# A change to a kernel

A Trainium2 kernel in raw Bass. Each change is traced through the code before it is run; then its result is given, and at the end why.

## The inputs

From the reference program:

~~~python
kernel_name = 'mk_gnn_resnorm_d4_gnn_r32_4dd994'
~~~

The reference program's inputs, by name, type and shape:

~~~text
x: float32 [3125, 64]
src: int32 [103125]
dst: int32 [103125]
edge_attr_3: float32 [103125, 3]
edge_attr_64: float32 [103125, 64]
L0_gnn_W: float32 [64, 128]
L0_gnn_attn_l: float32 [2, 64]
L0_gnn_attn_r: float32 [2, 64]
L0_gnn_bn_gamma: float32 [64]
L0_gnn_bn_beta: float32 [64]
L1_gnn_W_fc: float32 [256, 64]
L1_gnn_mu: float32 [4, 3]
L1_gnn_inv_sigma: float32 [4, 3]
L1_gnn_bias: float32 [64]
L3_gnn_W: float32 [64, 64]
L3_gnn_att_src: float32 [64]
L3_gnn_att_dst: float32 [64]
L3_gnn_bias: float32 [64]
~~~

## The kernel

This version passes the check below. Parts that the changes do not touch are left out, as marked.

~~~python
from contextlib import ExitStack
import concourse.bass as bass
from concourse import mybir
F32 = mybir.dt.float32
I32 = mybir.dt.int32
I16 = mybir.dt.int16
BF16 = mybir.dt.bfloat16
ALU = mybir.AluOpType
ACT = mybir.ActivationFunctionType
AX = mybir.AxisListType.X
N = 3125
E = 103125
D = 64
P = 128
J = 810
EP = P * J
NP = 125
NK = N // NP
G = 18
U = 5
NG = J // G
IT = NG // U
BIG = 1e37
EPS = 1e-5
SLOPE = 0.2
ROWW = [132, 256, 64, 66]
UNITS = [2, 4, 1, 1]
CORRW = [132, 64, 64, 66]
CH = [65, 64, 64, 65]
CHUNKS = [(0, 8), (8, 16), (16, 21), (21, 25)]
C = [0, 2, 4, 4]
GP = [G - c for c in C]
AHEAD = [0, 1, 1, 2]
LOTS = 5
LB = NK // LOTS
DVE_LOTS = [0, 3, 4, 4]
DRING = 5
class Step:
    def __init__(self, eng, sem):
        self.eng, self.sem, self.total, self.local, self.it, self.per = eng, sem, 0, 0, None, 0
    def link(self, ins):
        ins.then_inc(self.sem, 1)
        self.local += 1
        if self.it is None:
            self.total, self.local = self.total + 1, 0
            self.eng.wait_ge(self.sem, self.total)
        else:
            self.eng.wait_ge(self.sem, self.it * self.per + (self.total + self.local))
    def enter(self, it, per):
        self.it, self.per, self.local = it, per, 0
    def leave(self, iterations):
        assert self.local == self.per, (self.local, self.per)
        self.total += iterations * self.per
        self.it, self.local = None, 0
def gnn(nc, x, src, src_t, dst, attr3, attr64, w0, attn_l, attn_r, gamma, beta,
        w1, mu, inv_sigma, bias1, w3, att_src, att_dst, bias3, out):
    with ExitStack() as ctx:
        def sb(name, shape, dt=F32):
            return ctx.enter_context(nc.sbuf_tensor(name, shape, dt))
        def dram(name, shape, dt=F32):
            return nc.dram_tensor(name, shape, dt, kind="Internal").ap()
        def sem(name):
            return ctx.enter_context(nc.semaphore(name))
        dst_rows = dram("dst_rows", [P, J])
        start_tab = dram("start_tab", [N + 1, 1], I32)
        er_tab = dram("er_tab", [N, 2])
        er_edges = dram("er_edges", [EP + N, 2])
        x_tab = [x] + [dram(f"x_tab{l}", [N, D]) for l in (1, 2, 3)]
        run_tab = [dram(f"run_tab{l}", [EP + 1, ROWW[l]]) for l in range(4)]
        ring_big = sb("ring_big", [P, U * G * 65 + 2 * G * D])
        ring = ring_big[:, 0:U * G * 65].rearrange("p (s j f) -> p s j f", s=U, j=G)
        prod = ring_big[:, U * G * 65:].rearrange("p (h j f) -> p h j f", h=2, j=G)
        corr = ring_big[0:NP, 0:NK * 132]
        proj_t = ring_big[:, NK * 256:NK * 256 + 8 * NP].rearrange("p (b n) -> p b n", b=2)
        wz = sb("wz", [P, 4, 65 * (G + 1)])
        pseudo = wz[:, :, :].rearrange("p a c -> p (a c)")[:, 0:3 * J].rearrange("p (j d) -> p j d", d=3)
        before_loops = ring_big[:, U * G * 65:]
        dst_f = before_loops[:, 0:J + 1]
        prod_tail = ring_big[:, NK * 256 + 8 * NP:NK * 256 + 8 * NP + 4 * D]
        attb = before_loops[:, J + 1:J + 1 + 6 * P].rearrange("p (v c) -> p v c", v=6)
        dec_run = sb("dec_run", [P, 4, 65 * (G + 1)])
        dec = dec_run[:, 0:2, :]
        run = dec_run[:, 2:4, :]
        squares = dec_run[:, :, :].rearrange("p a c -> p (a c)")[:, 0:6 * J].rearrange(
            "p (b d j) -> p b d j", b=2, d=3)
        RROW = 2 * G * 132
        rows_big = sb("rows_big", [P, max(RROW + U * G * D, 2 * G * 256)])
        bond = rows_big[:, RROW:RROW + U * G * D].rearrange("p (s c) -> p s c", s=U)
        drows = rows_big[0:NP, 0:DRING * J].rearrange("p (s c) -> p s c", s=DRING)
        def hot(l, i):
            n = LB * C[l] * P // 2
            if l == 1:
                space, o = (before_loops, i * n) if i < 3 else (rows_big, 2 * G * 256 + (i - 3) * n)
            else:
                space, o = rows_big, 2400 + i * n
            return space[0:NP, o:o + n].bitcast(BF16).rearrange("p (b e) -> p b e", b=LB)
        ends = rows_big[0:NP, 0:NK * 256]
        er_mx = sb("er_mx", [P, 2 * J + 2 * (J + 1)])
        er = er_mx[:, 0:2 * J].rearrange("p (h j) -> p h j", h=2)
        mx = er_mx[:, 2 * J:]
        mxv = mx[:, :].rearrange("p (h j) -> p h j", h=2)
        er_raw = mx[:, 0:2 * J].rearrange("p (j h) -> p j h", h=2)
        neg = sb("neg", [P, J])
        keep = sb("keep", [P, J])
        gauss = sb("gauss", [P, 4, J])
        dot = sb("dot", [P, 2, G])
        def spare(l):
            return er_mx[0:NP, :] if l == 1 else gauss[0:NP, :, :].rearrange("p k j -> p (k j)")
        def split(l):
            return spare(l)[:, 0:NK * 96].bitcast(BF16).rearrange("p (k t f) -> p k t f", k=NK, t=3)
        def srow16(l, slot):
            n = C[l] * 65
            o = NK * 96 + slot % U % 2 * n
            return spare(l)[:, o:o + n].bitcast(I16).rearrange("p (c e) -> p c e", c=C[l])[:, :, 0:P]
        def srow32(l):
            if l == 1:
                return spare(1)[:, NK * 96 + 2 * C[1] * 65:NK * 96 + 2 * C[1] * 65 + C[1] * P].bitcast(I32)
            return er[0:NP, 1, 0:C[l] * P].bitcast(I32)
        logit = sb("logit", [P, 2, G])
        wexp_in = sb("wexp_in", [P, U, 2, 2, G])
        wexp = sb("wexp", [P, U, 2, 2, G])
        idx = sb("idx", [P, U, G], I32)
        dst_i = sb("dst_i", [P, J + 1], I32)
        nxt_i = sb("nxt_i", [P, 1], I32)
        nxt_f = sb("nxt_f", [P, 1])
        flags = sb("flags", [P, 8])
        sel = sb("sel", [P, N])
        ident = sb("ident", [P, P])
        ones = sb("ones", [P, P])
        diag = sb("diag", [P, 2, P])
        last_row = sb("last_row", [P, P])
        pass_b = sb("pass_b", [P, P])
        negpass_b = sb("negpass_b", [P, P])
        xs = sb("xs", [NP, NK, D])
        xw = sb("xw", [NP, NK, D])
        xt = sb("xt", [NP, NK, D])
        nid = sb("nid", [NP, NK])
        cross = sb("cross", [NP, NK])
        below = sb("below", [NP, NK])
        start_i = sb("start_i", [NP, NK], I32)
        next_i = sb("next_i", [NP, NK], I32)
        bound_i = sb("bound_i", [NP, NK], I32)
        startf = sb("startf", [NP, NK])
        nextf = sb("nextf", [NP, NK])
        has = sb("has", [NP, NK])
        norm = sb("norm", [NP, NK])
        end_i = sb("end_i", [NP, NK], I32)
        put_i = sb("put_i", [NP, NK], I32)
        negc = sb("negc", [NP, NK])
        nege = sb("nege", [NP, NK])
        small = sb("small", [NP, 3, 2, NK])
        er_n = sb("er_n", [NP, NK, 2])
        er_first = sb("er_first", [P, 2])
        total_i = sb("total_i", [1, 1], I32)
        w03 = sb("w03", [D, 192])
        wst0 = sb("wst0", [P, D])
        wst0h = sb("wst0h", [P, D])
        w1a = sb("w1a", [D, 4 * D])
        wst1 = sb("wst1", [P, 2, D])
        w1t = sb("w1t", [D, 4, D])
        w0t = sb("w0t", [P, D])
        w3t = sb("w3t", [D, D])
        att0 = sb("att0", [P, 2])
        att3 = sb("att3", [D, 2])
        vecs = sb("vecs", [P, 6, D])
        feat_b = sb("feat_b", [NP, 4, D])
        mu_b = sb("mu_b", [P, 12])
        inv_b = sb("inv_b", [P, 12])
        mi_b = sb("mi_b", [P, 12])
        carry_t = sb("carry_t", [P, 4, P + 1])
        mc = sb("mc", [P, 2, P + 1])
        cexp_in = sb("cexp_in", [P, 2, 2, P])
        cexp = sb("cexp", [P, 2, 2, P])
        tail_s = sb("tail_s", [P, 2, P])
        carry = sb("carry", [P, 256])
        st = sb("st", [NP, 12, NK])
        bn = sb("bn", [NP, 3, D])
        parts = prod_tail[0:NP, :].rearrange("p (c f) -> p c f", f=D)
        eps = sb("eps", [P, 1])
        zero = sb("zero", [P, 1])
        nexp_in = sb("nexp_in", [NP, 3, 2, NK])
        nexp = sb("nexp", [NP, 3, 2, NK])
        loop_logit = sb("loop_logit", [NP, NK])
        pt = [ctx.enter_context(nc.psum_tensor(f"pt{i}", [P, 512], F32)) for i in range(2)]
        pa = [ctx.enter_context(nc.psum_tensor(f"pa{i}", [P, 512], F32)) for i in range(4)]
        pb = [ctx.enter_context(nc.psum_tensor(f"pb{i}", [P, 512], F32)) for i in range(2)]
        dve_step = sem("dve_step")
        preset, dst_loaded, w_loaded, x_loaded, attr3_loaded = (sem(n) for n in (
            "preset", "dst_loaded", "w_loaded", "x_loaded", "attr3_loaded"))
        iota_done, total_ready, ident_ready = sem("iota_done"), sem("total_ready"), sem("ident_ready")
        dstf_ready, dst_stored, cross_ready = sem("dstf_ready"), sem("dst_stored"), sem("cross_ready")
        drow = [sem(f"drow{i}") for i in range(DRING)]
        drow_used, starts_ready, starts_stored, next_loaded, put_ready = (sem(n) for n in (
            "drow_used", "starts_ready", "starts_stored", "next_loaded", "put_ready"))
        zero_ready, zeroed, diag_ready, rows_bcast = (sem(n) for n in (
            "zero_ready", "zeroed", "diag_ready", "rows_bcast"))
        wt_psum, wt_copied, att_ready, vec_psum, vec_ready = (sem(n) for n in (
            "wt_psum", "wt_copied", "att_ready", "vec_psum", "vec_ready"))
        gauss_in, gauss_sq, gauss_sum, gauss_ready = (sem(n) for n in (
            "gauss_in", "gauss_sq", "gauss_sum", "gauss_ready"))
        ern_ready, ern_stored, er_first_in, er_put, er_loaded = (sem(n) for n in (
            "ern_ready", "ern_stored", "er_first_in", "er_put", "er_loaded"))
        x_ready, x_stored, sel_ready, negc_psum = (sem(n) for n in (
            "x_ready", "x_stored", "sel_ready", "negc_psum"))
        idx_loaded = [sem(f"idx_loaded{s}") for s in range(U)]
        gathered = [sem(f"gathered{s}") for s in range(U)]
        bond_loaded = [sem(f"bond_loaded{s}") for s in range(U)]
        slot_free = [sem(f"slot_free{l}") for l in range(4)]
        logits_ready = {l: sem(f"logits_ready{l}") for l in (0, 3)}
        w_ready = {l: sem(f"w_ready{l}") for l in (0, 3)}
        dec_ready = [sem(f"dec_ready{l}") for l in range(4)]
        scanned = [sem(f"scanned{l}") for l in range(4)]
        rows_copied = [sem(f"rows_copied{l}") for l in range(4)]
        row_free = [[sem(f"row_free{l}_{r}") for r in range(2)] for l in range(4)]
        tail_ready, tails_t, exp_in, exp_ready, carry_scanned, carry_back, carry_ready = (sem(n) for n in (
            "tail_ready", "tails_t", "exp_in", "exp_ready", "carry_scanned", "carry_back", "carry_ready"))
        corr_psum, corr_copied = sem("corr_psum"), sem("corr_copied")
        ends_in = [sem(f"ends_in{c}") for c in range(len(CHUNKS))]
        proj_read = sem("proj_read")
        agg_ready, agg_t, agg_tc, proj_done, stat_ready, stat_sum, sqrt_in, sqrt_out = (sem(n) for n in (
            "agg_ready", "agg_t", "agg_tc", "proj_done", "stat_ready", "stat_sum", "sqrt_in", "sqrt_out"))
        out_stored = sem("out_stored")
        split_ready = {l: sem(f"split_ready{l}") for l in (1, 2, 3)}
        srow_loaded = {l: sem(f"srow_loaded{l}") for l in (1, 2, 3)}
        srow_ready = {l: sem(f"srow_ready{l}") for l in (1, 2, 3)}
        hot_ready = {l: sem(f"hot_ready{l}") for l in (1, 2, 3)}
        hot_diff = {l: sem(f"hot_diff{l}") for l in (1, 2, 3)}
        hot_made = {l: sem(f"hot_made{l}") for l in (1, 2, 3)}
        hot_used = {l: sem(f"hot_used{l}") for l in (1, 2, 3)}
        filled = {l: sem(f"filled{l}") for l in (1, 2, 3)}
        assert NG == U * IT and J == G * NG
        def wz3(k, ch=65):
            return wz[:, k, :].rearrange("p (f j) -> p f j", f=65)[:, 0:ch, :]
        def dec3(k, ch=65):
            return dec[:, k, :].rearrange("p (f j) -> p f j", f=65)[:, 0:ch, :]
        def run3(k, ch=65):
            return run[:, k, :].rearrange("p (f j) -> p f j", f=65)[:, 0:ch, :]
        def row_slot(l, r):
            w = ROWW[l]
            return rows_big[:, r * G * w:(r + 1) * G * w].rearrange("p (j c) -> p j c", c=w)
        def run_store(l, g):
            return run_tab[l][0:EP, :].rearrange("(p j) c -> p j c", j=J)[:, bass.ds(g * G, G), :]
        def bank_blocks(l):
            per = 512 // CORRW[l]
            return [(b, min(b + per, NK)) for b in range(0, NK, per)]
        def chunk_of(k):
            return next(c for c, (b0, b1) in enumerate(CHUNKS) if b0 <= k < b1)
        ROUNDS = [sum(len(bank_blocks(m)) for m in range(l)) for l in range(5)]
        NPROJ = [1, 2, 0, 1]
        PROJ_READS = [0, len(CHUNKS), 2 * len(CHUNKS), 2 * len(CHUNKS)]
        SOFT = (0, 3)
# ... lines 252 to 261 left out
        COPIES = [2, 1, 1, 2]
        CREDIT = [4, 2, 1, 2]
        ROW_USES = [(0, 3), (0, 2), (1, 3), (1, 2), (2, 3)]
        def fetch_bank(c):
            return (pa + pb)[c]
        def rows_in(l):
            return 16 * (IT * sum(GP[:l]) + GP[l])
        def agg_of(l):
            if l == 1:
                return ends[:, :].rearrange("p (k c) -> p k c", k=NK)
            w = 128 if l == 0 else 64
            return wz[0:NP, :, :].rearrange("p a c -> p (a c)")[:, 0:NK * w].rearrange("p (k c) -> p k c", k=NK)
        block = ctx.enter_context(nc.Block())
        @block.sync
        def _(sp):
            def load_indices(l, g, s):
                sp.wait_ge(slot_free[l], g + 1)
                sp.dma_start(idx[:, s, :], src.rearrange("(p j) -> p j", j=J)[:, bass.ds(g * G, G)]
                             ).then_inc(idx_loaded[s], 16)
                if l == 0:
                    sp.dma_start(bond[:, s, :],
                                 attr64.rearrange("(p j) f -> p (j f)", j=J)[:, bass.ds(g * (G * D), G * D)]
                                 ).then_inc(bond_loaded[s], 16)
# ... lines 285 to 318 left out
            def store_er():
                sp.dma_start(er_tab.rearrange("(p k) h -> p k h", k=NK), er_n[:, :, :]).then_inc(ern_stored, 16)
            def load_er(n):
                sp.wait_ge(er_put, 16 * NK * n)
                sp.dma_start(er_raw, er_edges[0:EP, :].rearrange("(p j) h -> p j h", j=J)).then_inc(er_loaded, 16)
# ... lines 324 to 360 left out
        @block.gpsimd
        def _(pool):
            nc.gpsimd.iota(nid[:, :], [[1, NK]], base=0, channel_multiplier=NK,
                           allow_small_or_imprecise_dtypes=True).then_inc(iota_done, 1)
            nc.gpsimd.iota(ident[:, :], [[1, P]], base=0, channel_multiplier=-1,
                           allow_small_or_imprecise_dtypes=True).then_inc(iota_done, 1)
            nc.gpsimd.iota(total_i[:, :], [[1, 1]], base=E, channel_multiplier=0).then_inc(total_ready, 1)
            nc.gpsimd.iota(sel[:, :], [[1, N]], base=0, channel_multiplier=0,
                           allow_small_or_imprecise_dtypes=True).then_inc(iota_done, 1)
            def fetch_dst_rows():
                pool.wait_ge(dst_stored, 16)
                pool.wait_ge(cross_ready, 1)
                for k in range(NK):
                    if k >= DRING:
                        pool.wait_ge(drow_used, k - DRING + 1)
                    nc.gpsimd.indirect_dma_start(
                        drows[:, k % DRING, :], None, dst_rows,
                        bass.IndirectOffsetOnAxis(ap=bound_i[:, k:k + 1], axis=0)).then_inc(drow[k % DRING], 16)
            def gather_group(l, loads, s):
                pool.wait_ge(idx_loaded[s], loads + 16 * IT * l)
                nc.gpsimd.nop(nofuse=True)
                for j in range(GP[l]):
                    nc.gpsimd.indirect_dma_start(
                        ring[:, s, j, 0:D], None, x_tab[l],
                        bass.IndirectOffsetOnAxis(ap=idx[:, s, j:j + 1], axis=0)).then_inc(gathered[s], 16)
            def scatter_er(n):
                pool.wait_ge(ern_stored, 16 * n)
                if n == 1:
                    pool.wait_ge(put_ready, 1)
                    pool.wait_ge(zeroed, 80)
                for k in range(NK):
                    nc.gpsimd.indirect_dma_start(
                        er_edges, bass.IndirectOffsetOnAxis(ap=put_i[:, k:k + 1], axis=0),
                        er_n[:, k, :], None).then_inc(er_put, 16)
                nc.gpsimd.indirect_dma_start(
                    er_first[:, :], None, er_tab,
                    bass.IndirectOffsetOnAxis(ap=dst_i[:, 1:2], axis=0)).then_inc(er_first_in, 16)
            for l in range(4):
                if l > 0:
                    pool.wait_ge(x_stored, 16 * l)
                if l in SOFT:
                    gather_group(l, 16, 0)
                    if l == 0:
                        fetch_dst_rows()
                        gather_group(l, 16, 1)
                    scatter_er(1 if l == 0 else 2)
                    for s in range(2 if l == 0 else 1, U):
                        gather_group(l, 16, s)
                with nc.gpsimd.Fori(1 if l in SOFT else 0, IT) as it:
                    for s in range(U):
                        gather_group(l, it * 16 + 16, s)
                pool.wait_ge(row_free[l][0], 16 * (3 * IT + 1))
                pool.wait_ge(row_free[l][1], 16 * (2 * IT + 1))
                for k in range(NK):
                    nc.gpsimd.indirect_dma_start(
                        ends[:, k * ROWW[l]:(k + 1) * ROWW[l]], None, run_tab[l],
                        bass.IndirectOffsetOnAxis(ap=end_i[:, k:k + 1], axis=0)).then_inc(ends_in[chunk_of(k)], 16)
        @block.scalar
        def _(act):
            act.wait_ge(w_loaded, 16 * 15)
            nc.scalar.mul(wst0h[:, :], wst0[:, :], 0.5).then_inc(wt_copied, 1)
            act.wait_ge(wt_psum, 1)
            nc.scalar.copy(w0t[:, :], pb[0][:, 0:D]).then_inc(wt_copied, 1)
            nc.scalar.copy(w3t[:, :], pb[0][0:D, D:2 * D]).then_inc(wt_copied, 1)
            nc.scalar.copy(wst1[:, :, :], pb[0][:, 2 * D:4 * D].rearrange("p (a o) -> p a o", a=2)
                           ).then_inc(wt_copied, 1)
            nc.scalar.copy(w1t[:, :, :], pb[0][0:D, 4 * D:8 * D].rearrange("p (k o) -> p k o", k=4)).then_inc(wt_copied, 1)
            act.wait_ge(vec_psum, 1)
            nc.scalar.copy(vecs[:, :, :], pb[1][:, 0:6 * D].rearrange("p (v f) -> p v f", v=6)).then_inc(vec_ready, 1)
            act.wait_ge(gauss_in, 1)
            act.wait_ge(attr3_loaded, 16)
            for k in range(4):
                if k >= 2:
                    act.wait_ge(gauss_sum, k - 1)
                for d in range(3):
                    nc.scalar.activation(squares[:, k % 2, d, :], pseudo[:, :, d], ACT.Square,
                                         bias=mi_b[:, 3 * k + d:3 * k + d + 1],
                                         scale=inv_b[:, 3 * k + d:3 * k + d + 1]).then_inc(gauss_sq, 1)
            act.wait_ge(gauss_sum, 4)
            nc.scalar.activation(gauss[:, :, :], gauss[:, :, :], ACT.Exp, scale=-0.5).then_inc(gauss_ready, 1)
            def decays(l, g, s):
                act.wait_ge(scanned[l], g * UNITS[l] + 1)
                if l in SOFT:
                    for h in range(UNITS[l]):
                        nc.scalar.copy(dec3(h)[:, :, 1:G + 1],
                                       wexp[:, s, 1, h:h + 1, :].broadcast_to([P, 65, G])).then_inc(dec_ready[l], 1)
                else:
                    flag = keep if l == 1 else neg
                    nc.scalar.copy(dec3(s % 2, D)[:, :, 1:G + 1],
                                   flag[:, bass.ds(g * G, G)].rearrange("p (a j) -> p a j", a=1)
                                   .broadcast_to([P, D, G])).then_inc(dec_ready[l], 1)
            def store_rows(l, g, it, s):
                before, per = ROW_USES[s]
                units, ch, stride = UNITS[l], CH[l], ROWW[l] // UNITS[l]
                slot = row_slot(l, s % 2)
                act.wait_ge(row_free[l][s % 2], it * (16 * per) + 16 * (before + 1))
                for k in range(units):
                    act.wait_ge(scanned[l], g * units + (k + 2))
                    nc.scalar.copy(slot[:, :, k * stride:k * stride + ch],
                                   run3(k % 2, ch)[:, :, 1:G + 1].rearrange("p f j -> p j f")
                                   ).then_inc(rows_copied[l], 1)
                    if l in SOFT:
                        nc.scalar.copy(slot[:, :, k * stride + 65:k * stride + 66],
                                       mxv[:, k, bass.ds(g * G + 1, G)].rearrange("p (j a) -> p j a", a=1)
                                       ).then_inc(rows_copied[l], 1)
                act.wait_ge(rows_copied[l], g * (units * COPIES[l]) + (units * COPIES[l] + CREDIT[l]))
                act.dma_start(run_store(l, g), slot).then_inc(row_free[l][s % 2], 16)
            def load_srow(l, n):
                act.dma_start(srow32(l), src_t[bass.ds(n * G + GP[l], C[l]), :].rearrange("c e -> (c e)")
                              .partition_broadcast(NP)).then_inc(srow_loaded[l], 16)
            def prepare_columns(l, n, slot):
                act.wait_ge(srow_loaded[l], n * 16 + 16)
                act.wait_ge(hot_ready[l], n * DVE_LOTS[l] + DVE_LOTS[l])
                nc.scalar.copy(srow16(l, slot), srow32(l).rearrange("p (c e) -> p c e", c=C[l])
                               ).then_inc(srow_ready[l], 1)
                act.wait_ge(srow_ready[l], n + 1)
                if not isinstance(n, int) or n + 1 < NG:
                    load_srow(l, n + 1)
                for i in range(DVE_LOTS[l], LOTS):
                    act.wait_ge(hot_used[l], n * LOTS + (i + 1))
                    for b in range(LB):
                        k = i * LB + b
                        nc.scalar.activation(hot(l, i)[:, b, :].rearrange("p (c e) -> p c e", c=C[l]),
                                             srow16(l, slot), ACT.Abs, bias=nid[:, k:k + 1],
                                             scale=-1.0).then_inc(hot_diff[l], 1)
                    done = (LOTS - DVE_LOTS[l]) * LB
                    act.wait_ge(hot_diff[l], n * done + (i - DVE_LOTS[l] + 1) * LB)
                    nc.scalar.activation(hot(l, i), hot(l, i), ACT.Relu, bias=ones[0:NP, 0:1],
                                         scale=-1.0).then_inc(hot_made[l], 1)
            rounds = exps = roots = batch = 0
            def node_exp(t, shape_in):
                act.wait_ge(exp_in, exps + 1)
                nc.scalar.activation(t, shape_in, ACT.Exp).then_inc(exp_ready, 1)
            def node_sqrt(t, sums=None, scale=1.0 / D, bias=eps):
                act.wait_ge(sqrt_in, roots + 1)
                nc.scalar.activation(t, t if sums is None else sums, ACT.Sqrt, scale=scale,
                                     bias=bias[0:NP, :]).then_inc(sqrt_out, 1)
            for l in range(4):
                units = UNITS[l]
                nc.scalar.sem_inc(row_free[l][0], 16)
                nc.scalar.sem_inc(row_free[l][1], 16)
                nc.scalar.sem_inc(rows_copied[l], CREDIT[l])
                ahead = AHEAD[l]
                if ahead:
                    nc.scalar.sem_inc(hot_ready[l], 2 * DVE_LOTS[l])
                    load_srow(l, 0)
                    for n in range(ahead + 1):
                        prepare_columns(l, n, n)
                def act_group(it, s):
                    g = it * U + s
                    if l in SOFT:
                        act.wait_ge(logits_ready[l], g + 1)
                        nc.scalar.activation(wexp[:, s, :, 0:units, :], wexp_in[:, s, :, 0:units, :],
                                             ACT.Exp).then_inc(w_ready[l], 1)
                        act.wait_ge(w_ready[l], g + 1)
                    decays(l, g, s)
                    if l == 2:
                        act.wait_ge(gathered[s], it * (16 * GP[l]) + rows_in(l))
                        act.wait_ge(filled[2], g + 2)
                        nc.scalar.copy(wz3(s % 2, D)[:, :, 1:G + 1],
                                       ring[:, s, :, 0:D].rearrange("p j f -> p f j")).then_inc(slot_free[2], 1)
                    store_rows(l, g, it, s)
                    if ahead and (not isinstance(g, int) or g + ahead + 1 < NG):
                        prepare_columns(l, g + (ahead + 1), s + ahead + 1)
                with nc.scalar.Fori(0, IT - 1) as it:
                    for s in range(U):
                        act_group(it, s)
                for s in range(U):
                    act_group(IT - 1, s)
                if l in SOFT:
                    node_exp(cexp[:, :, 0:units, :], cexp_in[:, :, 0:units, :])
                    exps += 1
                act.wait_ge(carry_back, l + 1)
                width = CORRW[l]
                nc.scalar.copy(carry[:, 0:width], pb[1][:, 0:width]).then_inc(carry_ready, 1)
                for b0, b1 in bank_blocks(l):
                    act.wait_ge(corr_psum, rounds + 1)
                    nc.scalar.copy(corr[:, b0 * width:b1 * width],
                                   pa[rounds % 4][0:NP, 0:(b1 - b0) * width]).then_inc(corr_copied, 1)
                    rounds += 1
                width = 64 if l == 3 else 128
                for b0, b1 in CHUNKS:
                    if l in SOFT:
                        parts = 2 if l == 0 else 3
                        node_exp(nexp[:, 0:parts, 0:units, b0:b1], nexp_in[:, 0:parts, 0:units, b0:b1])
                        exps += 1
                    for lot in BATCHES[l][chunk_of(b0)][0]:
                        act.wait_ge(agg_t, batch + 1)
                        if batch >= 2:
                            act.wait_ge(proj_done, batch - 1)
                        nc.scalar.copy(proj_t[0:width, batch % 2, 0:len(lot) * NP],
                                       pt[batch % 2][0:width, 0:len(lot) * NP]).then_inc(agg_tc, 1)
                        batch += 1
                    if l in (1, 3) and b0:
                        node_sqrt(st[:, 1, last[0]:last[1]])
                        roots += 1
                    elif l == 2:
                        node_sqrt(st[:, 1, b0:b1])
                        roots += 1
                    last = b0, b1
                if l in (1, 3):
                    node_sqrt(st[:, 1, last[0]:last[1]])
                    roots += 1
                if l == 0:
                    node_sqrt(norm[:, :], scale=1.0, bias=zero)
                    roots += 1
                    act.wait_ge(stat_sum, 2)
                    node_sqrt(bn[:, 2, :], pb[0][0:NP, 0:D], 1.0 / N)
                    roots += 1
                    node_sqrt(st[:, 1, :])
                    roots += 1
        @block.tensor
        def _(pe):
            pe.wait_ge(diag_ready, 1)
            nc.tensor.matmul(pa[0][:, 0:256], ones[:, :], diag[:, 0:2, :].rearrange("p a b -> p (a b)"),
                             start=True, stop=True).then_inc(rows_bcast, 1)
            pe.wait_ge(w_loaded, 16 * 15)
            nc.tensor.transpose(pb[0][:, 0:D], w03[:, 0:128], ident[0:D, 0:D])
            nc.tensor.transpose(pb[0][0:D, D:2 * D], w03[:, 128:192], ident[0:D, 0:D])
            for a in range(2):
                last = nc.tensor.transpose(pb[0][:, (2 + a) * D:(3 + a) * D], w1a[:, a * 128:(a + 1) * 128],
                                           ident[0:D, 0:D])
            for k in range(4):
                last = nc.tensor.transpose(pb[0][0:D, (4 + k) * D:(5 + k) * D], w1a[:, k * D:(k + 1) * D], ident[0:D, 0:D])
            last.then_inc(wt_psum, 1)
            pe.wait_ge(wt_copied, 5)
            pe.wait_ge(att_ready, 1)
            for v in range(4):
                nc.tensor.matmul(pb[1][:, v * D:(v + 1) * D], attb[:, v, :], w0t[:, :], start=True, stop=True)
            for v in range(4, 6):
                last = nc.tensor.matmul(pb[1][:, v * D:(v + 1) * D], attb[0:D, v, :], w3t[:, :], start=True, stop=True)
            last.then_inc(vec_psum, 1)
            rounds = stats = 0
            for l in range(4):
                units, ch, w = UNITS[l], CH[l], CORRW[l]
                stride = ROWW[l] // units
                if AHEAD[l]:
                    pe.wait_ge(split_ready[l], 1)
                    def fetch(it, s):
                        g = it * U + s
                        pe.wait_ge(filled[l], g + 1)
                        for i in range(LOTS):
                            made = DVE_LOTS[l]
                            if i < made:
                                pe.wait_ge(hot_ready[l], g * made + (2 * made + i + 1))
                            else:
                                pe.wait_ge(hot_made[l], g * (LOTS - made) + (i - made + 1))
                            for b in range(LB):
                                for c in range(C[l]):
                                    last = nc.tensor.matmul(
                                        fetch_bank(c)[:, 0:3 * D], hot(l, i)[:, b, c * P:(c + 1) * P],
                                        split(l)[:, i * LB + b, :, :].rearrange("p t f -> p (t f)"),
                                        start=(i == 0 and b == 0), stop=(i == LOTS - 1 and b == LB - 1))
                            last.then_inc(hot_used[l], 1)
                    with nc.tensor.Fori(0, IT) as it:
                        for s in range(U):
                            fetch(it, s)
                pe.wait_ge(tail_ready, l + 1)
                if l in SOFT:
                    nc.tensor.matmul(pt[0][:, 0:units * P], ones[:, :],
                                     diag[:, 0:units, :].rearrange("p a b -> p (a b)"), start=True, stop=True)
                for k in range(units):
                    last = nc.tensor.transpose(pb[0][0:ch, k * P:(k + 1) * P],
                                               wz3(k, ch)[:, :, 0:1].rearrange("p f a -> p (f a)"), ident[:, :])
                last.then_inc(tails_t, 1)
                pe.wait_ge(carry_scanned, l + 1)
                if l == 1:
                    for k in range(4):
                        last = nc.tensor.matmul(pb[1][:, 0:D], carry_t[0:D, k, 0:P], w1t[:, k, :],
                                                start=(k == 0), stop=(k == 3))
                else:
                    for k in range(units):
                        last = nc.tensor.transpose(pb[1][:, k * stride:k * stride + ch], carry_t[0:ch, k, 0:P],
                                                   ident[0:ch, 0:ch])
# ... lines 635 to 645 left out
                for b0, b1 in bank_blocks(l):
# ... lines 647 to 652 left out
                    rounds += 1
                if not NPROJ[l]:
                    continue
                width = 64 if l == 3 else 128
# ... lines 657 to 660 left out
                def arrived(c):
                    if l == 1:
                        b0, b1 = CHUNKS[c]
                        pe.wait_ge(ends_in[c], 16 * 2 * (b1 - b0))
                    else:
                        pe.wait_ge(agg_ready, (0 if l == 0 else len(CHUNKS)) + c + 1)
                def turn(n, lot):
                    if n >= 2:
                        pe.wait_ge(agg_tc, n - 1)
                    for i, (b, c) in enumerate(lot):
                        last = nc.tensor.transpose(pt[n % 2][0:width, i * NP:(i + 1) * NP],
                                                   agg[:, b, c * 128:c * 128 + width], ident[0:NP, 0:NP])
                    last.then_inc(agg_t, 1)
# ... lines 674 to 698 left out
        def _(dve):
# ... lines 700 to 721 left out
            CONT, SINGLE, NEXT, PASS, STOP, TAKE = range(6)
            def fl(i):
                return flags[:, i:i + 1]
            v.tensor_tensor(keep[:, :], dst_f[:, 1:J + 1], dst_f[:, 0:J], ALU.is_equal)
            v.tensor_tensor(fl(CONT), first, dst_f[:, 0:1], ALU.is_equal)
# ... lines 727 to 759 left out
            def node_dot(dst_ap, vec):
                link(v.tensor_tensor(xt[:, :, :], xs[:, :, :], vec.rearrange("p (a f) -> p a f", a=1)
                                     .broadcast_to([NP, NK, D]), ALU.mult))
                link(v.tensor_reduce(dst_ap, xt[:, :, :], AX, ALU.add))
# ... lines 764 to 798 left out
            def expand_er(n, heads):
                dve.wait_ge(er_loaded, 16 * n)
                dve.wait_ge(er_first_in, 16 * n)
                for h in range(heads):
                    last_scan = v.tensor_tensor_scan(er[:, h, :], keep[:, :], er_raw[:, :, h], er_first[:, h:h + 1],
                                                     ALU.mult, ALU.add)
                link(last_scan)
                link(v.memset(mxv[:, :, 0:1], -BIG))
            def split_features(l, t):
                link(v.tensor_copy(split(l)[:, :, 0, :], t))
                link(v.tensor_tensor(xw[:, :, :], t, split(l)[:, :, 0, :], ALU.subtract))
                link(v.tensor_copy(split(l)[:, :, 1, :], xw[:, :, :]))
                link(v.tensor_tensor(xw[:, :, :], xw[:, :, :], split(l)[:, :, 1, :], ALU.subtract))
                link(v.tensor_copy(split(l)[:, :, 2, :], xw[:, :, :]))
                v.sem_inc(split_ready[l], 1)
                v.sem_inc(hot_used[l], LOTS)
                v.sem_inc(filled[l], 1)
            def make_hot(l, g, slot):
                if isinstance(g, int) and g >= NG:
                    return
                dve.wait_ge(srow_ready[l], g + 1)
                for i in range(DVE_LOTS[l]):
                    dve.wait_ge(hot_used[l], g * LOTS + (i + 1))
                    for b in range(LB):
                        k = i * LB + b
                        last_hot = v.tensor_scalar(hot(l, i)[:, b, :].rearrange("p (c e) -> p c e", c=C[l]),
                                                   srow16(l, slot), nid[:, k:k + 1], None, ALU.is_equal)
                    last_hot.then_inc(hot_ready[l], 1)
            def fill(l, g, slot):
                if isinstance(g, int) and g >= NG:
                    return
                slot = slot % U
                dve.wait_ge(hot_used[l], g * LOTS + 2 * LOTS)
                dve.wait_ge(slot_free[l], g + 1)
                for c in range(C[l]):
                    ins = v.tensor_reduce(ring[:, slot, GP[l] + c, 0:D],
                                          fetch_bank(c)[:, 0:3 * D].rearrange("p (t f) -> p f t", t=3),
                                          AX, ALU.add)
                ins.then_inc(filled[l], 1)
            def prepare(l):
                op_max = l == 2
                for k in range(4):
                    v.memset(wz3(k)[:, :, 0:1], -BIG if op_max else 0.0)
                for k in range(2):
                    ins = v.memset(dec3(k)[:, :, 0:1], -BIG if op_max else 0.0)
                link(ins)
                v.sem_inc(scanned[l], 1)
# ... lines 846 to 874 left out
            def scans(l, g, s):
# ... lines 876 to 887 left out
                def keep_last(k):
                    to = wz3((s + 1) % U % 2 if l == 2 else k, ch)
                    dve.wait_ge(scanned[l], g * units + (k + 2))
                    return v.tensor_copy(to[:, :, 0:1], run3(k % 2, ch)[:, :, G:G + 1])
                for k in range(units):
                    if l in SOFT or k == 0:
                        dve.wait_ge(dec_ready[l], g * (units if l in SOFT else 1) + ((k if l in SOFT else 0) + 1))
                    dve.wait_ge(rows_copied[l], g * (units * COPIES[l]) + (k * COPIES[l] + 1))
# ... lines 896 to 904 left out
            def loop_soft(l):
                a, f = (7, 2) if l == 0 else (6, 2)
                def group(it, s):
                    g = it * U + s
                    nxt = it + 1 if s == U - 1 else it
                    if l == 3:
                        fill(l, g + 1, s + 1)
                        make_hot(l, g + 2, s + 2)
                    if not isinstance(g, int) or g + 1 < NG:
                        logits(l, g + 1, nxt, (s + 1) % U)
                    scans(l, g, s)
# ... lines 916 to 928 left out
                def group(it, s):
                    g = it * U + s
                    fill(l, g, s)
                    make_hot(l, g + 1, s + 1)
                    if l == 1:
                        dve.wait_ge(gathered[s], it * (16 * GP[l]) + rows_in(l))
                        dve.wait_ge(filled[1], g + 2)
                    scans(l, g, s)
# ... lines 937 to 983 left out
            def bk(ap, n):
                return ap.rearrange("p (k a) -> p k a", a=1).broadcast_to([NP, ap.shape[1], n])
            def bf(ap, n=NK):
                return ap.rearrange("p (a f) -> p a f", a=1).broadcast_to([NP, n, D])
            def merge_soft(l, b0, b1):
                nonlocal n_exp
# ... lines 990 to 1000 left out
                def both(ap):
                    return ap[:, b0:b1].rearrange("p (a k) -> p a k", a=1).broadcast_to([NP, heads, nk])
                s0, s1 = x0[:, 0:heads, :], x1[:, 0:heads, :]
                m_all, den = m_all[:, 0:heads, :], den[:, 0:heads, :]
# ... lines 1005 to 1039 left out
            def root(t):
                nonlocal n_root
                v.sem_inc(sqrt_in, 1)
                n_root += 1
                dve.wait_ge(sqrt_out, n_root)
                link(v.reciprocal(t, t))
            def free_slots(l):
                if l == 3:
                    link(v.memset(ring[:, :, :, D:D + 1], 1.0))
                v.sem_inc(slot_free[l], U)
            def projected(l, b0, b1):
                dve.wait_ge(proj_done, BATCHES[l][chunk_of(b0)][1])
                p = pa[chunk_of(b0)][0:NP, 0:(b1 - b0) * D].rearrange("p (k f) -> p k f", f=D)
                w = xw[:, b0:b1, :]
                if l == 0:
                    ins = v.tensor_copy(w, p)
                else:
                    ins = v.tensor_tensor(w, w, p, ALU.add)
                link(ins)
                v.sem_inc(proj_read, 1)
            def layer_norm(l, b0, b1):
                mean, var = st[:, 0, b0:b1], st[:, 1, b0:b1]
                w, t = xw[:, b0:b1, :], xt[:, b0:b1, :]
                link(v.tensor_reduce(mean, w, AX, ALU.add))
                link(v.scalar_tensor_tensor(w, bk(mean, D), -1.0 / D, w, ALU.mult, ALU.add))
# ... lines 1065 to 1079 left out
            def part_sum(c):
                b0, b1 = CHUNKS[c]
                projected(0, b0, b1)
                link(v.tensor_reduce(parts[:, c, :], xw[:, b0:b1, :].rearrange(by_f), AX, ALU.add))
                v.sem_inc(stat_ready, 1)
            dve.wait_ge(corr_copied, ROUNDS[1])
# ... lines 1086 to 1093 left out
            dve.wait_ge(stat_sum, 1)
            link(v.scalar_tensor_tensor(xw[:, :, :], bf(pb[0][0:NP, 0:D]), -1.0 / N, xw[:, :, :], ALU.mult, ALU.add))
            link(v.tensor_tensor(xt[:, :, :], xw[:, :, :], xw[:, :, :], ALU.mult))
            link(v.tensor_reduce(bn[:, 0, :], xt[:, :, :].rearrange(by_f), AX, ALU.add))
            v.sem_inc(stat_ready, 1)
            root(bn[:, 2, :])
            link(v.tensor_tensor(bn[:, 2, :], bn[:, 2, :], feat_b[:, 0, :], ALU.mult))
            link(v.tensor_tensor(xw[:, :, :], xw[:, :, :], bf(bn[:, 2, :]), ALU.mult))
            link(v.tensor_tensor(xw[:, :, :], xw[:, :, :], bf(feat_b[:, 1, :]), ALU.add))
            link(v.scalar_tensor_tensor(xw[:, :, :], xw[:, :, :], 0.0, xs[:, :, :], ALU.max, ALU.add))
            layer_norm(0, 0, NK)
            v.sem_inc(x_ready, 1)
# ... lines 1106 to 1110 left out
            dve.wait_ge(x_stored, 16)
            link(v.tensor_scalar(xw[:, :, :], xs[:, :, :], 2.0, None, ALU.mult))
            link(v.tensor_tensor(xw[:, :, :], xw[:, :, :], bf(feat_b[:, 2, :]), ALU.add))
            dve.wait_ge(corr_copied, ROUNDS[2])
            link(v.tensor_tensor(xw[:, :, :], xw[:, :, :], corr[:, 0:NK * D].rearrange("p (k f) -> p k f", k=NK),
                                 ALU.add))
            free_slots(2)
# ... lines 1118 to 1120 left out
            v.sem_inc(x_ready, 1)
            link(v.tensor_tensor(xs[:, :, :], xw[:, :, :], bk(st[:, 1, :], D), ALU.mult))
            prepare(2)
            split_features(2, xt[:, :, :])
# ... lines 1125 to 1131 left out
            for c, (b0, b1) in enumerate(CHUNKS):
                dve.wait_ge(ends_in[c], 16 * 3 * (b1 - b0))
                w = xw[:, b0:b1, :]
                link(v.tensor_tensor(w, corr2[:, b0:b1, :], ends2[:, b0:b1, :], ALU.max))
                link(v.tensor_tensor(w, w, bk(norm[:, b0:b1], D), ALU.mult))
# ... lines 1137 to 1150 left out
            dve.wait_ge(x_stored, 48)
            link(v.tensor_tensor(xw[:, :, :], xs[:, :, :], bf(feat_b[:, 3, :]), ALU.add))
            dve.wait_ge(corr_copied, ROUNDS[4])
            for c, (b0, b1) in enumerate(CHUNKS):
# ... lines 1155 to 1162 left out
_INS = ["x", "src", "src_t", "dst", "edge_attr_3", "edge_attr_64", "L0_gnn_W", "L0_gnn_attn_l", "L0_gnn_attn_r",
        "L0_gnn_bn_gamma", "L0_gnn_bn_beta", "L1_gnn_W_fc", "L1_gnn_mu", "L1_gnn_inv_sigma", "L1_gnn_bias",
        "L3_gnn_W", "L3_gnn_att_src", "L3_gnn_att_dst", "L3_gnn_bias"]
def kernel(**inputs):
# ... lines 1167 to 1171 left out
    for name in _INS:
# ... lines 1173 to 1180 left out
        args.append(nc.dram_tensor(f"in_{name}", a.shape, mybir.dt.from_np(a.dtype), kind="ExternalInput").ap())
    args.append(nc.dram_tensor("out_0", (N, D), F32, kind="ExternalOutput").ap())
    gnn(nc, *args)
    return _run(nc, [arrays], core_ids=[0]).results[0]["out_0"]
~~~

## The check

Each version is built for the chip and then run in the instruction-level simulator with its race detector on. The run must end, and the outputs must be finite and agree with the reference within bounds. A version can fail by a data race, a semaphore race, a deadlock, NaN or inf, wrong values, a read of memory that it has not written, or a refusal by the build. The simulator fills memory that was never written with NaN and refuses most reads of bytes that still belong to an earlier tile. The race detector takes semaphore waits and drains, with what follows from them, as order. Queue order serves between TensorE's matmuls and transposes, except in the row-tile case below; on another engine it does not order a compute instruction's write after an earlier compute instruction's read, whatever the distance. It also counts as data races, when nothing orders them, two engines on one PSUM bank and 32-partition quadrant, reads included; two matmuls from different row tiles of one tiling mode into one bank and quadrant; and two Pool instructions in which different Q7 cores both read or both write the same 16 partitions, the cores being counted from each operand's start partition. A wait on an engine's compute instruction covers its earlier compute instructions. Most reads of SBUF or PSUM bytes last written under another tensor's name are refused, padding included.

## Change 1, to the kernel above

~~~diff
--- before.py
+++ after.py
@@ -468,7 +468,7 @@
             def load_srow(l, n):
                 act.dma_start(srow32(l), src_t[bass.ds(n * G + GP[l], C[l]), :].rearrange("c e -> (c e)")
                               .partition_broadcast(NP)).then_inc(srow_loaded[l], 16)
-            def prepare_columns(l, n, slot):
+            def convert_srow(l, n, slot):
                 act.wait_ge(srow_loaded[l], n * 16 + 16)
                 act.wait_ge(hot_ready[l], n * DVE_LOTS[l] + DVE_LOTS[l])
                 nc.scalar.copy(srow16(l, slot), srow32(l).rearrange("p (c e) -> p c e", c=C[l])
@@ -476,6 +476,7 @@
                 act.wait_ge(srow_ready[l], n + 1)
                 if not isinstance(n, int) or n + 1 < NG:
                     load_srow(l, n + 1)
+            def hot_lots(l, n, slot):
                 for i in range(DVE_LOTS[l], LOTS):
                     act.wait_ge(hot_used[l], n * LOTS + (i + 1))
                     for b in range(LB):
@@ -505,9 +506,13 @@
                     nc.scalar.sem_inc(hot_ready[l], 2 * DVE_LOTS[l])
                     load_srow(l, 0)
                     for n in range(ahead + 1):
-                        prepare_columns(l, n, n)
+                        convert_srow(l, n, n)
+                        hot_lots(l, n, n)
                 def act_group(it, s):
                     g = it * U + s
+                    more = ahead and (not isinstance(g, int) or g + ahead + 1 < NG)
+                    if more:
+                        convert_srow(l, g + (ahead + 1), s + ahead + 1)
                     if l in SOFT:
                         act.wait_ge(logits_ready[l], g + 1)
                         nc.scalar.activation(wexp[:, s, :, 0:units, :], wexp_in[:, s, :, 0:units, :],
@@ -520,8 +525,8 @@
                         nc.scalar.copy(wz3(s % 2, D)[:, :, 1:G + 1],
                                        ring[:, s, :, 0:D].rearrange("p j f -> p f j")).then_inc(slot_free[2], 1)
                     store_rows(l, g, it, s)
-                    if ahead and (not isinstance(g, int) or g + ahead + 1 < NG):
-                        prepare_columns(l, g + (ahead + 1), s + ahead + 1)
+                    if more:
+                        hot_lots(l, g + (ahead + 1), s + ahead + 1)
                 with nc.scalar.Fori(0, IT - 1) as it:
                     for s in range(U):
                         act_group(it, s)
~~~

### Trace

1. The diff by hunks:
   - Hunk 1 renames the head of `prepare_columns` to `convert_srow`. It has the waits on `srow_loaded` and `hot_ready`, the copy from `srow32` to `srow16`, `srow_ready`, and the next `load_srow`.
   - Hunk 2 makes the remainder `hot_lots`. It has the lots from `DVE_LOTS[l]` to 4, with `hot_used`, `hot_diff` and `hot_made`.
   - Hunk 3 calls both in turn in the prologue for `n` in 0..ahead.
   - Hunk 4 adds `more` and calls `convert_srow(l, g + (ahead + 1), s + ahead + 1)` first in `act_group`, before exp, `decays` and `store_rows`.
   - Hunk 5 leaves only `hot_lots` after `store_rows`.
   - No new buffer, operand, bank or semaphore appears.

2. Hunks 1 to 3. The prologue runs the same instructions in the same order as before: convert 0, lots 0, convert 1, lots 1, and for layer 3 also n=2. There, n=2 goes to buffer 0 again and waits `hot_ready` >= 2*4+4 = 12. The credit is 8, so this needs `make_hot(0)`. Nothing is altered here.

3. Hunk 4, `more`. With `ahead` = 0 (layer 0) it is 0 and falsy. In the Fori `g` is symbolic, so `more` is true. In the unrolled last round `g` is an int from 40 to 44 (NG = 45, IT = 9). For layer 1, `g + 2 < 45` holds up to g=42. Convert and lots use the same flag, so each n from 0 to 44 is converted once and used once. The counts agree.

4. Could the earlier convert deadlock? In layer 1 at group g, n = g+2. It waits `srow_loaded` >= 16n+16, met by the load issued in convert n-1. It waits `hot_ready` >= 3n+3. The credit is 6, so n-1 calls of `make_hot` are needed, namely 0..n-2, the last being `make_hot(g)`. The DVE issues that in group g-1, after `fill(l, g - 1, ...)`, which needs PE fetch(g-1). That fetch needs hot lots of g-1, which ACT made long before. For layer 3, n = g+3 needs `make_hot(g+1)`, again from DVE group g-1. No cycle shows.

5. Overwriting `srow32`: `load_srow(l, n + 1)` follows `act.wait_ge(srow_ready[l], n + 1)`, which is the completion of the copy that read it. That still stands, so the DMA is ordered after the read.

6. Overwriting `srow16`. The address is `o = NK * 96 + slot % U % 2 * n`, so the buffer goes by `slot % 5 % 2`. Slots 0,1,2,3,4 give buffers 0,1,0,1,0, and slot 5 gives 5 % 5 % 2 = 0. Hence row 4 and row 5 both sit in buffer 0, as do 9 and 10, and so on. At those wraps, converting n overwrites row n-1, not row n-2.

7. Question: before convert 5 writes buffer 0, is every reader of row 4 done? The readers are ACT's own Abs instructions in `hot_lots(l, 4, ...)` and the DVE's `make_hot(l, 4, 4)`, which reads `srow16(l, slot)` in its `tensor_scalar`.

8. The ACT readers. `hot_lots` waits `act.wait_ge(hot_diff[l], n * done + (i - DVE_LOTS[l] + 1) * LB)` before each Relu. In layer 1, done = 2*5 = 10; for n=4, i=4 the value is 40+10 = 50, meaning all Abs of row 4 have completed. That closes the ACT side.

9. The DVE reader, layer 1. Convert 5 is now issued in `act_group` g=3 (n = 3+2, slot 3+2 = 5), before `store_rows(1, 3, ...)`. Its own wait is `hot_ready` >= 5*3+3 = 18. With credit 6 this is 12 increments, four calls of `make_hot`, rows 0..3. `make_hot(4)` raises it from 18 to 21, so the wait is met without it.

10. Other waits ACT has passed by then:
    - `store_rows` of g=2 waited `scanned[1]` for the scans of group 2. The printed DVE group runs `fill(l, g, s)`, `make_hot(l, g + 1, s + 1)`, then `scans(l, g, s)`. Group 2's scans therefore cover `make_hot(3)` only.
    - `hot_lots(1, 4, ...)` waited `hot_used` up to 4*5+5 = 25. With initial 5 this is fetches 0..3 on PE.
    - PE fetch(3) waits `filled` >= 4 (initial 1 plus fills 0..2) and hot lots of row 3. It does not wait on anything after `make_hot(4)`.

11. When does the DVE run `make_hot(4)`? It is in DVE group 3, after `fill(1, 3, 3)`, which waits `hot_used` >= 3*5+10 = 25. That is the same event that releases ACT's last lot of row 4. Then 15 `tensor_scalar` instructions read buffer 0. ACT does five Abs and a Relu for its last lot, then goes straight to convert 5, with only the `srow_loaded` and `hot_ready` waits above. Both streams start from the same release and nothing joins them.

12. What ordered this before: `prepare_columns` came after `store_rows(g)`. That function waits `act.wait_ge(scanned[l], g * units + (k + 2))`, the scan of group g, which stands behind `make_hot(g+1)` = `make_hot(n-1)` on the DVE. A wait on an engine's compute instruction covers its earlier compute instructions, so row 4's readers were done. The move steps in front of precisely that wait. The Trainium skill's architecture page states that engines run in parallel and synchronise only through semaphores, so no queue order helps across ACT and DVE.

13. Layers 2 and 3. In layer 2 the same group order gives the same loss at s=3. In layer 3, n = g+3 and the DVE does `make_hot(l, g + 2, s + 2)` before `scans(l, g, s)`. Convert at g now knows only scans of g-1, thus `make_hot(g+1)` = n-2. At s=2, slot 5 shares buffer 0 with row n-1, and the hole is there too. Parts of loop_plain, loop_soft and scans are left out; the printed calls fix the order used here.

14. Hunk 5. `hot_lots` keeps its position after `store_rows` and reads the row converted earlier in the same group. `srow_ready` was waited on by ACT itself in the convert, so its read after the write is ordered.

15. Weighing. Counts and liveness hold. The write of `srow16` for row 5 has no ordering with the DVE reads of row 4 in the same bytes, and this recurs at every wrap in layers 1, 2 and 3. It exists on any schedule as an unordered pair; wrong one-hot columns would be a further consequence only if timing makes the copy land early. The forecast is a data race, met first in layer 1 at group 3.

Verdict before the run: it fails with a data race (chance of passing: 5 in 100).

### Result

The version failed with a data race.

~~~text
RaceCondition: Single-core race (core 0)
WRITE(er_mx) without proper synchronization with prior op READ(er_mx) which is DVE instruction #1103, but this WRITE is only synchronized with DVE instructions through #1084.
Prior Instruction I-8124 : DVE TensorScalarPtr out=[dt.bfloat16@ring_big_set+15284:[[16308, 125], [1, 256]]] in=[dt.int16@er_mx_set+4800:[[6484, 125], [130, 2], [1, 128]], dt.float32@nid_set+14:[[25, 125], [1, 1]]] op0=AluOpType.is_equal reverse0=False op1=AluOpType.bypass reverse1=False apply_transpose=False is_tensor_scalar_addr=False is_scalar_tensor_tensor=False is_tensor_tensor_scan=False negate_second_output=False  update:S[hot_ready1]++1
Current Instruction I-3216 : ACT TensorCopy wait:S[hot_ready1]>=R[Activation_tmp_3213] out=[dt.int16@er_mx_set+4800:[[6484, 125], [130, 2], [1, 128]]] in=[dt.int32@er_mx_set+2660:[[3242, 125], [1, 256]]]  update:S[srow_ready1]++1
~~~

## Trying a fix

Steps 9 to 12 found it: at `er_mx` offset 4800, buffer 0, ACT I-3216 writes while DVE #1103 (I-8124) may read; the order reaches #1084. `convert_srow` needs row n-1's `make_hot` complete, so its `hot_ready` threshold must rise by `DVE_LOTS[l]`, in every layer.

~~~diff
--- before.py
+++ after.py
@@ -471,5 +471,5 @@
             def convert_srow(l, n, slot):
                 act.wait_ge(srow_loaded[l], n * 16 + 16)
-                act.wait_ge(hot_ready[l], n * DVE_LOTS[l] + DVE_LOTS[l])
+                act.wait_ge(hot_ready[l], n * DVE_LOTS[l] + 2 * DVE_LOTS[l])
                 nc.scalar.copy(srow16(l, slot), srow32(l).rearrange("p (c e) -> p c e", c=C[l])
                                ).then_inc(srow_ready[l], 1)
~~~

With the credit of 2 * `DVE_LOTS[l]`, the new threshold counts the `make_hot` calls of rows 0 to n-1, so both old readers of either buffer are done. The new risk is deadlock. At group g the awaited call stands before `scans(l, g, s)` and needs fetches that earlier `hot_lots` already required, so no cycle shows; left-out prologue lines remain a small doubt. The early position of the conversion stays. Chance of passing: 90 in 100.

The patched version passed the check.

The pass confirms that the raised `hot_ready` threshold closes the fault, and that no deadlock shows; the patched version was not run on a chip. It also adds order: only at the wraps does row n follow row n-1 in its buffer, so at other slots the overlap of the copy with `make_hot` of row n-1 is given up. The early conversion stays. In the prologue the raised wait rests on `make_hot` calls of the DVE in left-out lines, so there only the run shows that no deadlock arises.

## Why change 1 failed

The rule, that engines are ordered only by semaphores, is the Trainium skill's architecture page. A copy into a rotating buffer must be ordered after every reader of the row it replaces; across engines a wait at the copy or earlier in its queue gives that order. Before the change the `scanned` wait in `store_rows(l, g, it, s)` gave it, standing behind the DVE's reads of row n-1. On a chip a late DVE read could take row n's columns; not run.

The trace in hindsight. Steps 6 and 9 to 12 decided it: the wrap of `slot % U % 2`, the credit in `hot_ready` (18 - 6 = 12 increments, rows 0..3), and the `scanned` wait that the move steps in front of. The message settles layer 1, the buffer and the two engines. It names neither row nor group, so row 5 at group 3 is only likely. Step 1 miscounts the hunks: the diff has four, and those that it calls 3 and 4 are both in the third, so the hunk numbers in steps 2, 3 and 14 follow the wrong count. What these steps say of the code does not depend on it. The holes in layers 2 and 3 of step 13 were not run in the failing version, and that step leaned on partly printed loops. The patched version closes them by the same count, since its wait proves rows 0 to n-1 in each layer.

To carry over. When a copy into a rotating buffer is moved ahead of a block, list the waits in that block, and check the slot formula at its wrap: `slot % U % 2` with U = 5 reuses a buffer after one step, so a wait that proves n-2 is not enough.
